# A change to a kernel

A Trainium2 kernel in raw Bass. Each change is traced through the code before it is run; then its result is given, and at the end why.

## The inputs

From the reference program:

~~~python
kernel_name = 'mk_flamingo_gated_d1_seqx_r8_3669c9'
~~~

The reference program's inputs, by name, type and shape:

~~~text
x: float32 [32, 128, 128]
ctx_1024: float32 [32, 120, 128]
mask_SxS2_ik0: int32 [128, 120]
g_xattn: float32 [1]
g_ffn: float32 [1]
L0_xattn_Wq: float32 [128, 128]
L0_xattn_bq: float32 [128]
L0_xattn_Wk: float32 [128, 128]
L0_xattn_bk: float32 [128]
L0_xattn_Wv: float32 [128, 128]
L0_xattn_bv: float32 [128]
L0_xattn_Wo: float32 [128, 128]
L0_xattn_bo: float32 [128]
L0_ffn_gate_w: float32 [128, 8]
L0_ffn_gate_b: float32 [8]
L0_ffn_w1: float32 [8, 128, 512]
L0_ffn_b1: float32 [8, 512]
L0_ffn_w2: float32 [8, 512, 128]
L0_ffn_b2: float32 [8, 128]
~~~

## The kernel

This version passes the check below. Parts that the changes do not touch are left out, as marked.

~~~python
from contextlib import ExitStack
import concourse.bass as bass
from concourse import mybir
F32 = mybir.dt.float32
F32R = mybir.dt.float32r
I32 = mybir.dt.int32
U32 = mybir.dt.uint32
ALU = mybir.AluOpType
ACT = mybir.ActivationFunctionType
AX_X = mybir.AxisListType.X
B, LQ, D = 32, 128, 128
LK = 120
NH, DK = 16, 8
NE, FF = 8, 512
NC = FF // 128
GB = 4
NG = B // GB
HG = 4
NHG = NH // HG
NP = GB * NHG
TOK = GB * LQ
KEYS = GB * LK
EPS = 1e-5
MASKED = -1e30
NR = GB * NG + 6
EXTRAS = {0: (("V", 0), ("Z", 1), ("RANK", -2)), 1: (("PROJ", -1), ("C", 1), None),
          2: (("K", 1), ("Q", 1), ("Z2", -1)), 3: (("GATE", -1), None, None)}
FIRST = ("Z", "C", "K", "Q", "V")
SB = (2, 2, 2, 2)
NB = len(SB)
SB0 = [sum(SB[:b]) for b in range(NB)]
LAST = [SB0[b] + SB[b] for b in range(NB)]
TS = 256
TH = TS // 128
NTB = [(2 * n * TOK + NE * (TS - 1)) // TS for n in SB]
N0 = [sum(NTB[:b]) for b in range(NB + 1)]
NTM = max(NTB)
CAP = max(SB) * TOK
NJ = CAP // TS
ROWS = NE * CAP + NE * TS
NZS = 2
W_B1 = FF + NC * D
W_B2 = W_B1 + NC
WROW = W_B2 + D
NW = 4
NZ = 6
ROUTE_1, ROUTE = 4, 17
R_COUNT = 10
R_POS = 13
NTAB, TAB_AT = 17, 11
NYG = 8
NPT = 8
ZROW = 8 * D
NIT = 48
LEAD = TH + 1
OPENING = ((-2, (0, 1)), (-1, (2,))) if TH == 2 else ((-1, (0, 1)),)
SUBS = [2 * TH * (n + 1) for n in NTB]
CA = NC // TH
PAIRS = 4
DRAIN_PAIRS = {32: 3, 33: 2, 34: 2, 35: 2, 36: 2, 37: 2}
NEVER = 10 ** 6
def round_plan():
    subs, pre, k = {}, {}, 0
    for b in range(NB):
        j, k = 0, max(k, GB * (LAST[b] + 1) + 3)
        if k < NR:
            pre[k - 1] = b
        while j < SUBS[b] and k < NR:
            n = 2 * DRAIN_PAIRS.get(k, PAIRS)
            subs[k] = [(b, i) for i in range(j, min(j + n, SUBS[b]))]
            j, k = j + n, k + 1
    return subs, pre
PLAN, PRE = round_plan()
ROUND_OF = {key: k for k, keys in PLAN.items() for key in keys}
PLANNED = [sum(1 for key in ROUND_OF if key[0] == b) for b in range(NB)]
FIRST_SUB = min(PLAN)
LAST_U = NHG * (FIRST_SUB - 1) + 1
STEPS = [(b, i) for b in range(NB) for i in [o[0] for o in OPENING] + list(range(SUBS[b] // 2))]
STEP = {key: m for m, key in enumerate(STEPS)}
LATE = B + 1
def rows_in(b, i):
    if i < 0:
        return dict(OPENING)[i]
    return (i + LEAD,) if i + LEAD < TH * NTB[b] else ()
def rows_out(i):
    return i - TH if i >= TH else None
ZT_THROUGH = [sum(1 for key in STEPS[:m + 1] if rows_in(*key)) for m in range(len(STEPS))]
YO_THROUGH = [sum(1 for key in STEPS[:m + 1] if rows_out(key[1]) is not None) for m in range(len(STEPS))]
STEP_OF_ROWS = {(b, q): m for m, (b, i) in enumerate(STEPS) for q in rows_in(b, i)}
def step_round(b, i):
    if i < 0:
        return min([k for k, c in PRE.items() if c == b], default=NEVER)
    return ROUND_OF.get((b, 2 * i + 1), NEVER)
LATE_STEP = min(m for m, key in enumerate(STEPS) if step_round(*key) >= LATE)
LATE_U = min(TH * N0[b] + i for b in range(NB) for i in range(TH * NTB[b]) if ROUND_OF.get((b, 2 * i), NEVER) >= LATE)
def late_step(m):
    return m >= LATE_STEP and (m - LATE_STEP) % 2 == 0
def late_u(a):
    return a >= LATE_U and (a - LATE_U) % 2 == 0
def prior(n, late):
    return max([m for m in (n - 1, n - 2) if m >= 0 and late(m) == late(n)], default=None)
def tile_of(n):
    b = max(b for b in range(NB) if N0[b] <= n)
    return b, n - N0[b]
def rows_of(q):
    b, i = tile_of(q // TH)
    return b, TH * i + q % TH
def in_u(n):
    return n % 2 == 1 and n <= LAST_U
def prior_t(n):
    return max([m for m in range(max(n - 3, 0), n) if in_u(m) == in_u(n)], default=-1)
NGATHER = 2 * B
COMBINE_EVERY = max(1, (SUBS[-1] - 16) // (2 * GB * SB0[-1]))
def sb_of(F):
    return max(b for b in range(NB) if SB0[b] <= F)
def entries_of(k):
    G, p = divmod(k, GB)
    found = []
    for one in EXTRAS[p]:
        F = G + one[1] if one else -1
        if one and (0 < F if one[0] in FIRST else 0 <= F) and F < NG:
            found.append((one[0], F))
        else:
            found.append(None)
    return found
def entry_order():
    order = [(name, 0) for name in FIRST]
    for k in range(NR):
        order += [key for key in entries_of(k) if key]
    return {key: n for n, key in enumerate(order)}
ENTRY = entry_order()
def at(group, per_group, k):
    return group * per_group + k
def wait(eng, sem, value):
    if value > 0:
        eng.wait_ge(sem, value)
def build(nc, x, ctx, mask, g_x, g_f, wq, bq, wk, bk, wv, bv, wo, bo, gate_w, gate_b, w1, b1, w2, b2,
          ident, sel, iota, hmask, out):
    with ExitStack() as es:
        def sb(name, shape, dt=F32):
            return es.enter_context(nc.sbuf_tensor(name, shape, dt))
        def ps(name):
            return es.enter_context(nc.psum_tensor(name, [128, 512], F32))
        def sem(name):
            return es.enter_context(nc.semaphore(name))
        zs = [nc.dram_tensor(f"zs{b}", [ROWS, D], F32, kind="Internal").ap() for b in range(NZS)]
        ys = [nc.dram_tensor(f"ys{b}", [NTB[b] * TS, D], F32, kind="Internal").ap() for b in range(NB)]
        wpk = nc.dram_tensor("wpk", [NE, 128, WROW], F32, kind="Internal").ap()
        b2d = nc.dram_tensor("b2d", [NE, D], F32, kind="Internal").ap()
        X = sb("X", [128, B, D])
        ctx_sb = sb("ctx_sb", [LK, B, D])
        I = sb("I", [128, 128])
        I_r = sb("I_r", [128, 128], F32R)
        iota_sb = sb("iota_sb", [128, NE])
        it_i = sb("it_i", [128, NIT], I32)
        it = sb("it", [128, NIT])
        tri_i = sb("tri_i", [128, 128], I32)
        tri = sb("tri", [128, 128], F32R)
        zero = sb("zero", [128, ZROW])
        one_f = sb("one_f", [128, 128])
        jt = sb("jt", [128, NJ])
        ones = sb("ones", [128, 128], F32R)
        ebase = sb("ebase", [128, NE])
        upto = sb("upto", [128, NE, NE])
        hm = sb("hm", [128, HG])
        mbias = sb("mbias", [128, LK])
        mb_r = sb("mb_r", [128, LK], F32R)
        mask_i = sb("mask_i", [128, LK], I32)
        mtmp = sb("mtmp", [128, 4])
        gx = sb("gx", [128, 1])
        gf = sb("gf", [128, 1])
        tx = sb("tx", [128, 1])
        tf = sb("tf", [128, 1])
        wq_sb = sb("wq_sb", [128, NHG, 32])
        wk_sb = sb("wk_sb", [128, NHG, 32])
        bq_raw = sb("bq_raw", [128, NHG])
        bk_raw = sb("bk_raw", [128, NHG])
        bqn = sb("bqn", [128, 1])
        bkn = sb("bkn", [128, 1])
        wv_sb = sb("wv_sb", [128, D])
        bv_sb = sb("bv_sb", [128, 1])
        bvb = sb("bvb", [128, 128])
        wo_sb = sb("wo_sb", [128, D])
        bo_sb = sb("bo_sb", [128, D])
        wg_sb = sb("wg_sb", [128, NE])
        bg_sb = sb("bg_sb", [128, NE])
        b2_sb = sb("b2_sb", [128, NE])
        b2t = sb("b2t", [NE, D])
        eps4 = sb("eps4", [128, GB])
        mhalf4 = sb("mhalf4", [128, GB])
        stat1 = sb("stat1", [128, GB, 6])
        mv1 = sb("mv1", [128, GB, 2])
        rstd1 = sb("rstd1", [128, 2, GB])
        stat2 = sb("stat2", [128, GB, 6])
        mv2 = sb("mv2", [128, GB, 2])
        rstd2 = sb("rstd2", [128, 2, GB])
        z1 = sb("z1", [128, GB, D])
        z2 = sb("z2", [128, 2, GB, D])
        z1T = sb("z1T", [128, TOK])
        cT = sb("cT", [128, KEYS])
        Q = sb("Q", [128, 2, TOK])
        Kb = sb("Kb", [128, 2, HG, KEYS])
        Kt = sb("Kt", [128, KEYS])
        Vm = sb("Vm", [LK, 2, GB * HG, NHG * (32 + DK)])
        oneV = sb("oneV", [LK, NHG, 32])
        nmax = sb("nmax", [128, 4, HG])
        P = sb("P", [128, 4, HG, LK])
        PT = sb("PT", [LK, NPT, HG * LQ])
        orec = sb("orec", [128, LQ])
        OT = sb("OT", [128, TOK])
        xb = sb("xb", [128, GB, D])
        z2T = sb("z2T", [128, TOK])
        gs = sb("gs", [128, GB, NE])
        tot = sb("tot", [128, NE])
        top = sb("top", [128, GB, 8])
        idx = sb("idx", [128, GB, 8], U32)
        idxf = sb("idxf", [128, GB, 2])
        diff = sb("diff", [128, GB])
        ediff = sb("ediff", [128, GB])
        esum = sb("esum", [128, GB])
        prec = sb("prec", [128, GB])
        pw = sb("pw", [128, NG, 2, GB])
        hot = sb("hot", [128, NG, 2, GB, NE])
        Mh = sb("Mh", [128, GB, NE], F32R)
        CU = sb("CU", [128, B + NB, NE], F32R)
        pe8 = sb("pe8", [128, GB, NE])
        pm = sb("pm", [128, 2, GB, NE])
        posf = sb("posf", [128, NG, 2, GB])
        st8 = sb("st8", [128, NE])
        corr = sb("corr", [128, NE])
        hcor = sb("hcor", [128, max(SB) * 2 * GB, NE])
        ycor = sb("ycor", [128, max(SB) * 2 * GB])
        ysum = sb("ysum", [128, max(SB) * 2 * GB])
        ypos = sb("ypos", [128, NG, 2, GB], U32)
        posu = sb("posu", [128, NG, 2, GB], U32)
        tcmp = sb("tcmp", [128, NE, NJ])
        nt8 = sb("nt8", [128, NE])
        tend = sb("tend", [128, NE, NE])
        end8 = sb("end8", [128, NE])
        icmp = sb("icmp", [128, NTM, NE])
        imul = sb("imul", [128, NTM, NE])
        exf = sb("exf", [128, NTM])
        stf = sb("stf", [128, NTM])
        rowa = sb("rowa", [128, NTM])
        rowt = sb("rowt", [128, NTM])
        tab = sb("tab", [128, NB, 2, NTM], I32)
        wbuf = sb("wbuf", [128, NW, WROW])
        zin = sb("zin", [128, NZ, TH, D])
        zT = sb("zT", [128, 2, TS])
        H = sb("H", [128, 2, NC, TS])
        yo = sb("yo", [128, 2, TH, D])
        yg = sb("yg", [128, NYG, D])
        spare = sb("spare", [128, 1])
        Sb = [ps(f"S{g}") for g in range(NHG)]
        Tb = ps("T")
        Eb = ps("E")
        Ob = ps("O")
        Ub = ps("U")
        in_first = sem("in_first")
        in_const = sem("in_const")
        in_x = [sem(f"in_x{r}") for r in range(2)]
        in_ctx = [sem(f"in_ctx{r}") for r in range(3)]
        b2t_done = sem("b2t_done")
        b2d_done = sem("b2d_done")
        wpk_done = sem("wpk_done")
        zs_clear = [sem(f"zs_clear{b}") for b in range(NZS)]
        out_done = sem("out_done")
        prep_dve = sem("prep_dve")
        prep_pool = sem("prep_pool")
        tanh_done = sem("tanh_done")
        const_done = sem("const_done")
        bvo_ready = sem("bvo_ready")
        e_ready = sem("e_ready")
        e_free = sem("e_free")
        s_ready = sem("s_ready")
        s_free = sem("s_free")
        ln1_step = sem("ln1_step")
        rstd1_done = sem("rstd1_done")
        z1_done = sem("z1_done")
        max_done = sem("max_done")
        t_ready = sem("t_ready")
        pt_act = sem("pt_act")
        pt_dve = sem("pt_dve")
        pv_done = sem("pv_done")
        kb_done = sem("kb_done")
        o_free = sem("o_free")
        orec_done = sem("orec_done")
        xb_done = sem("xb_done")
        ln2_step = sem("ln2_step")
        rstd2_done = sem("rstd2_done")
        z2_done = sem("z2_done")
        b2p_ready = sem("b2p_ready")
        route_step = sem("route_step")
        ediff_done = sem("ediff_done")
        pw_step = sem("pw_step")
        table_step = sem("table_step")
        tot_read = sem("tot_read")
        scat = [sem(f"scat{r}") for r in range(2)]
        w_in = [sem(f"w_in{r}") for r in range(NW)]
        z_in = [sem(f"z_in{r}") for r in range(NZ)]
        zt_done = sem("zt_done")
        u_ready = sem("u_ready")
        h_done = sem("h_done")
        y_ready = sem("y_ready")
        yo_done = sem("yo_done")
        y_out = [sem(f"y_out{r}") for r in range(2)]
        yg_in = [sem(f"yg_in{r}") for r in range(NYG)]
        comb_done = sem("comb_done")
        block = es.enter_context(nc.Block())
        N_FIRST = 16 * 8
        N_CONST = 16 * 10
        N_WPK = 16 * (NE + 3)
        X_PARTS = ((GB, 2 * GB), (2 * GB, B))
        C_PARTS = ((0, GB), (GB, 2 * GB), (2 * GB, B))
        def group_x(G):
            return X[:, G * GB:(G + 1) * GB, :]
        def batch_x(G, i):
            return X[:, G * GB + i, :]
        def bank(*key):
            return Sb[ENTRY[key]] if ENTRY[key] < NHG else Eb
        def ready(eng, *key):
            eng.wait_ge(e_ready, ENTRY[key] + 1)
        def freed(eng, *key):
            eng.wait_ge(e_free, ENTRY[key] + 1)
        def copied(eng, n):
            if n >= 0:
                eng.wait_ge(pt_act if n % NHG >= 2 else pt_dve, 2 * (n // NHG) + n % 2 + 1)
        def t_bank(n):
            return Ub if in_u(n) else Tb
        def u_bank(a):
            return Tb if late_u(a) else Ub
        def y_bank(m):
            return Sb[0] if late_step(m) else Ob
        def stores_before(b, i, r):
            return sum(1 for n in range(N0[b] + i) if n % 2 == r)
        def gathers_before(b):
            return 2 * GB * SB0[b]
        @block.sync
        def _(sp):
            sp.dma_start(X[:, 0:GB, :], x[0:GB].rearrange("b q d -> q b d")).then_inc(in_first, 16)
            sp.dma_start(I[:], ident).then_inc(in_first, 16)
            for dst, src in ((wk_sb[:], wk[:, :, 0:32]), (bk_raw[:], bk), (wq_sb[:], wq[:, :, 0:32]), (bq_raw[:], bq),
                             (hm[:], hmask), (wv_sb[:], wv)):
                sp.dma_start(dst, src).then_inc(in_first, 16)
            b0, b1_ = C_PARTS[0]
            sp.dma_start(ctx_sb[:, b0:b1_, :], ctx[b0:b1_].rearrange("b k d -> k b d")).then_inc(in_ctx[0], 16)
            sp.dma_start(mask_i[:], mask).then_inc(in_const, 16)
            for dst, src in ((gx, g_x), (gf, g_f), (bo_sb, bo), (bg_sb, gate_b), (iota_sb, iota)):
                sp.dma_start(dst[:], src.partition_broadcast(128)).then_inc(in_const, 16)
            for dst, src in ((wo_sb[:], wo), (bv_sb[:], bv), (wg_sb[:], gate_w), (b2_sb[:], b2)):
                sp.dma_start(dst, src).then_inc(in_const, 16)
            for r, (b0, b1_) in enumerate(X_PARTS):
                sp.dma_start(X[:, b0:b1_, :], x[b0:b1_].rearrange("b q d -> q b d")).then_inc(in_x[r], 16)
                c0, c1 = C_PARTS[r + 1]
                sp.dma_start(ctx_sb[:, c0:c1, :], ctx[c0:c1].rearrange("b k d -> k b d")).then_inc(in_ctx[r + 1], 16)
            sp.wait_ge(prep_pool, 3)
            for b in range(NZS):
                sp.dma_start(zs[b].rearrange("(p n r) d -> p n (r d)", p=128, r=ZROW // D),
                             zero[:].unsqueeze(1).broadcast_to((128, ROWS // 128 * D // ZROW, ZROW))).then_inc(zs_clear[b], 16)
                if b == 0:
                    sp.dma_start(wpk[:, :, 0:FF], w1).then_inc(wpk_done, 16)
                    for e in range(NE):
                        sp.dma_start(wpk[e, :, FF:W_B1].rearrange("p (c d) -> p c d", c=NC),
                                     w2[e].rearrange("(c p) d -> p c d", p=128)).then_inc(wpk_done, 16)
                    sp.dma_start(wpk[:, :, W_B1:W_B2].rearrange("e p c -> p e c"),
                                 b1.rearrange("p (e c) -> p e c", e=NE)).then_inc(wpk_done, 16)
                    sp.wait_ge(b2t_done, 1)
                    sp.dma_start(b2d, b2t[:]).then_inc(b2d_done, 16)
                    sp.wait_ge(b2d_done, 16)
                    sp.dma_start(wpk[:, :, W_B2:WROW].rearrange("e p d -> p e d"),
                                 b2d.partition_broadcast(128)).then_inc(wpk_done, 16)
            def load_w(n):
                b, i = tile_of(n)
                if i == 0:
                    sp.wait_ge(table_step, NTAB * b + TAB_AT)
                wait(sp, yo_done, TH * (n - NW + 1))
                e = sp.value_load(tab[0:1, b, 1, i:i + 1], min_val=0, max_val=NE - 1)
                sp.dma_start(wbuf[:, n % NW, :], wpk[bass.ds(e, 1)].squeeze(0)).then_inc(w_in[n % NW], 16)
            def load_z(n):
                b, i = tile_of(n)
                if i == 0:
                    for q in range(2):
                        sp.wait_ge(scat[q], 16 * 2 * GB * ((LAST[b] + 1 - q) // 2))
                if n >= NZ:
                    c, j = tile_of(n - NZ)
                    sp.wait_ge(zt_done, ZT_THROUGH[STEP_OF_ROWS[c, TH * j + TH - 1]])
                row = sp.value_load(tab[0:1, b, 0, i:i + 1], min_val=0, max_val=ROWS - TS)
                sp.dma_start(zin[:, n % NZ, :, :], zs[b % NZS][bass.ds(row, TS)].rearrange("(h p) d -> p h d", p=128)
                             ).then_inc(z_in[n % NZ], 16)
            def store(b, i):
                n = N0[b] + i
                sp.wait_ge(yo_done, TH * (n + 1))
                sp.dma_start(ys[b][i * TS:(i + 1) * TS].rearrange("(h p) d -> p h d", p=128),
                             yo[:, n % 2, :, :]).then_inc(y_out[n % 2], 16)
            def result(G):
                sp.wait_ge(comb_done, 2 * GB * (G + 1))
                sp.dma_start(out[G * GB:(G + 1) * GB].rearrange("b q d -> q b d"), group_x(G)).then_inc(out_done, 16)
            sp.wait_ge(wpk_done, N_WPK)
            w_next = z_next = 0
            for b in range(NB):
                for i in range(-1, NTB[b]):
                    if i >= 0:
                        store(b, i)
                    known = N0[b + 1]
                    if b + 1 < NB and ROUND_OF.get((b, 2 * TH * (i + 2) - 1), NEVER) > GB * (LAST[b + 1] + 1) + 1:
                        known = N0[b + 2]
                    if i >= 0 or b == 0:
                        while w_next < min(N0[b] + i + 1 + NW, known):
                            load_w(w_next)
                            w_next += 1
                        while z_next < min(N0[b] + i + 1 + NZ, known):
                            load_z(z_next)
                            z_next += 1
            for G in range(NG):
                result(G)
            sp.wait_ge(out_done, 16 * NG)
        @block.tensor
        def _(pe):
            mm = nc.tensor.matmul
            def entry(*key):
                if ENTRY[key] >= len(FIRST):
                    pe.wait_ge(e_free, ENTRY[key])
                return bank(*key)
            def z_entry(G):
                a = entry("Z", G)
                pe.wait_ge(z1_done, G + 1)
                for i in range(GB):
                    last = nc.tensor.transpose(a[:, i * LQ:(i + 1) * LQ], z1[:, i, :], I[:])
                last.then_inc(e_ready, 1)
            def c_entry(G):
                a = entry("C", G)
                pe.wait_ge(in_ctx[min(G, 2)], 16)
                for i in range(GB):
                    last = nc.tensor.transpose(a[:, i * LK:(i + 1) * LK], ctx_sb[:, G * GB + i, :], I[0:LK, 0:LK])
                last.then_inc(e_ready, 1)
            def k_entry(G):
                a = entry("K", G)
                freed(pe, "C", G)
                mm(a[:, 0:KEYS], wk_sb[:].rearrange("p g r -> p (g r)"), cT[:], start=True, stop=True).then_inc(e_ready, 1)
            def q_entry(G):
                a = entry("Q", G)
                freed(pe, "Z", G)
                mm(a[:], wq_sb[:].rearrange("p g r -> p (g r)"), z1T[:], start=True, stop=True).then_inc(e_ready, 1)
            def v_entry(G):
                a = entry("V", G)
                freed(pe, "C", G)
                for i in range(GB):
                    last = mm(a[0:LK, i * D:(i + 1) * D], cT[:, i * LK:(i + 1) * LK], wv_sb[:], start=True, stop=True)
                last.then_inc(e_ready, 1)
            def add_mask(n):
                if n < NHG:
                    freed(pe, "Q", 0)
                else:
                    pe.wait_ge(s_free, n - NHG + 1)
                mm(Sb[n % NHG][:, 0:HG * LK].rearrange("p (j k) -> p j k", j=HG), I_r[:],
                   mb_r[:].unsqueeze(1).broadcast_to((128, HG, LK)), start=True, stop=False)
            def scores(k):
                G, i = divmod(k, GB)
                if i == 0:
                    freed(pe, "Q", G)
                    pe.wait_ge(kb_done, G + 1)
                for g in range(NHG):
                    r = slice(32 * g, 32 * g + 32)
                    mm(Sb[g][:, 0:HG * LK].rearrange("p (j k) -> p j k", j=HG), Q[r, G % 2, i * LQ:(i + 1) * LQ],
                       Kb[r, G % 2, :, i * LK:(i + 1) * LK], start=False, stop=True,
                       tile_position=(32 * g, 0)).then_inc(s_ready, 1)
            def transposes(n):
                pe.wait_ge(s_free, n + 1)
                copied(pe, prior_t(n))
                for j in range(HG):
                    last = nc.tensor.transpose(t_bank(n)[0:LK, j * LQ:(j + 1) * LQ], P[:, n % 4, j, :], I[:])
                last.then_inc(t_ready, 1)
            begun = {"batches": 0, "step": None}
            def steps_read():
                if begun["step"] is not None:
                    wait(pe, yo_done, YO_THROUGH[begun["step"]])
                    wait(pe, zt_done, ZT_THROUGH[begun["step"]])
            def values(k):
                G, i = divmod(k, GB)
                copied(pe, NHG * k + 1)
                copied(pe, NHG * k + NHG - 1)
                if i == 0:
                    freed(pe, "V", G)
                pe.wait_ge(o_free, k + 1)
                steps_read()
                for g in range(NHG):
                    for j in range(HG):
                        mm(Ob[32 * j:32 * j + 32, 0:LQ], Vm[:, G % 2, i * HG + j, 32 * g:32 * g + 32],
                           PT[:, (NHG * k + g) % NPT, j * LQ:(j + 1) * LQ],
                           start=(g == 0), stop=(g == NHG - 1), tile_position=(0, 32 * j))
            def sums(k):
                steps_read()
                begun["batches"] = k + 1
                for g in range(NHG):
                    for j in range(HG):
                        last = mm(Ob[32 * j:32 * j + 32, LQ:2 * LQ], oneV[:, g, :],
                                  PT[:, (NHG * k + g) % NPT, j * LQ:(j + 1) * LQ],
                                  start=(g == 0), stop=(g == NHG - 1), tile_position=(0, 32 * j))
                last.then_inc(pv_done, 1)
            def proj_entry(G):
                a = entry("PROJ", G)
                pe.wait_ge(o_free, at(G, GB, GB) + 1)
                for i in range(GB):
                    last = mm(a[:, i * D:(i + 1) * D], OT[:, i * LQ:(i + 1) * LQ], wo_sb[:], start=True, stop=True)
                last.then_inc(e_ready, 1)
            def z2_entry(F):
                a = entry("Z2", F)
                pe.wait_ge(z2_done, F + 1)
                for i in range(GB):
                    last = nc.tensor.transpose(a[:, i * LQ:(i + 1) * LQ], z2[:, F % 2, i, :], I[:])
                last.then_inc(e_ready, 1)
            def gate_entry(F):
                a = entry("GATE", F)
                freed(pe, "Z2", F)
                for i in range(GB):
                    last = mm(a[:, i * NE:(i + 1) * NE], z2T[:, i * LQ:(i + 1) * LQ], wg_sb[:], start=True, stop=True)
                last.then_inc(e_ready, 1)
            def rank_entry(F):
                a, c0 = entry("RANK", F), F * GB + sb_of(F)
                pe.wait_ge(route_step, at(F, ROUTE, R_COUNT))
                mm(a[:, 0:GB * NE], tri[:], Mh[:].rearrange("p i e -> p (i e)"), start=True, stop=False)
                last = mm(a[:, 0:GB * NE], ones[:], CU[:, c0:c0 + GB, :].rearrange("p i e -> p (i e)"), start=False,
                          stop=True)
                if F + 1 in LAST:
                    last = mm(a[:, GB * NE:(GB + 1) * NE], ones[:], CU[:, c0 + GB, :], start=True, stop=True)
                last.then_inc(e_ready, 1)
            entries = {"Z": z_entry, "C": c_entry, "K": k_entry, "Q": q_entry, "V": v_entry, "PROJ": proj_entry,
                       "Z2": z2_entry, "GATE": gate_entry, "RANK": rank_entry}
            def first_product(b, i):
                n, a = N0[b] + i // TH, TH * N0[b] + i
                pe.wait_ge(w_in[n % NW], 16 * (n // NW + 1))
                pe.wait_ge(zt_done, ZT_THROUGH[STEP_OF_ROWS[b, TH * (i // TH) + TH - 1]])
                before = prior(a, late_u)
                if before is not None:
                    pe.wait_ge(h_done, CA * (before + 1))
                if a == 0:
                    copied(pe, LAST_U)
                if a == LATE_U:
                    copied(pe, NHG * B - 1)
                for c in range(CA):
                    h = i % TH * CA + c
                    last = mm(u_bank(a)[:, c * TS:(c + 1) * TS], wbuf[:, n % NW, h * 128:(h + 1) * 128],
                              zT[:, n % 2, :], start=True, stop=True)
                last.then_inc(u_ready, 1)
            def y_step(b, i):
                m = STEP[b, i]
                y = y_bank(m)
                before = prior(m, late_step)
                if before is not None:
                    wait(pe, yo_done, YO_THROUGH[before])
                    wait(pe, zt_done, ZT_THROUGH[before])
                if m == LATE_STEP:
                    pe.wait_ge(s_free, NHG * B)
                if not late_step(m):
                    pe.wait_ge(o_free, begun["batches"] + 1)
                    begun["step"] = m
                q = rows_out(i)
                if q is not None:
                    n, h = N0[b] + q // TH, q % TH
                    pe.wait_ge(h_done, NC * (n + 1))
                    for c in range(NC):
                        last = mm(y[:, 2 * 128:3 * 128], H[:, n % 2, c, h * 128:(h + 1) * 128],
                                  wbuf[:, n % NW, FF + c * D:FF + (c + 1) * D], start=(c == 0), stop=(c == NC - 1))
                for q in rows_in(b, i):
                    n, h = N0[b] + q // TH, q % TH
                    c0 = 3 if i != OPENING[0][0] else 2 + (TH * N0[b] + q) % 2
                    pe.wait_ge(z_in[n % NZ], 16 * (n // NZ + 1))
                    last = nc.tensor.transpose(y[:, c0 * 128:(c0 + 1) * 128], zin[:, n % NZ, h, :], I[:])
                last.then_inc(y_ready, 1)
            def pair(keys):
                for b, j in keys:
                    i, q = divmod(j, 2)
                    if q == 1:
                        y_step(b, i)
                    elif i < TH * NTB[b]:
                        first_product(b, i)
            def round_(k):
                ks = PLAN.get(k, [])
                old, new = 0 <= k - 1 < B, k + 1 < B
                first, second, third = entries_of(k)
                if old:
                    transposes(NHG * k - 1)
                if first:
                    entries[first[0]](first[1])
                if old:
                    values(k - 1)
                for g in range(NHG - 1):
                    pair(ks[2 * g:2 * g + 2])
                    if new:
                        add_mask(NHG * (k + 1) + g)
                    if k < B:
                        transposes(NHG * k + g)
                if old:
                    sums(k - 1)
                pair(ks[6:7])
                if second:
                    entries[second[0]](second[1])
                pair(ks[7:8])
                if k in PRE:
                    for i, _ in OPENING:
                        y_step(PRE[k], i)
                if third:
                    entries[third[0]](third[1])
                if new:
                    add_mask(NHG * (k + 1) + NHG - 1)
                    scores(k + 1)
            pe.wait_ge(in_first, N_FIRST)
            z_entry(0)
            c_entry(0)
            pe.wait_ge(prep_dve, 3)
            k_entry(0)
            q_entry(0)
            v_entry(0)
# ... lines 614 to 631 left out
        def _(act):
            def exps(n):
                act.wait_ge(max_done, n + 1)
                wait(act, t_ready, n - 3)
                a = Sb[n % NHG]
                for j in range(HG):
                    ins = nc.scalar.activation(P[:, n % 4, j, :], a[:, j * LK:(j + 1) * LK], ACT.Exp,
                                               bias=nmax[:, n % 4, j:j + 1])
                ins.then_inc(s_free, 1)
            def copy_pt(n):
                act.wait_ge(t_ready, n + 1)
                wait(act, pv_done, n // NHG - 1)
                nc.scalar.copy(PT[:, n % NPT, :], t_bank(n)[0:LK, :]).then_inc(pt_act, 1)
# ... lines 645 to 660 left out
            def hidden(b, i):
                n, a = N0[b] + i // TH, TH * N0[b] + i
                act.wait_ge(u_ready, a + 1)
                if n >= 2:
                    c, j = tile_of(n - 2)
                    act.wait_ge(y_ready, STEP[c, TH * (j + 1) + TH - 1] + 1)
                for c in range(CA):
                    h = i % TH * CA + c
                    nc.scalar.activation(H[:, n % 2, h, :], u_bank(a)[:, c * TS:(c + 1) * TS], ACT.Relu,
                                         bias=wbuf[:, n % NW, W_B1 + h:W_B1 + h + 1]).then_inc(h_done, 1)
            def pair(keys):
                for b, j in keys:
                    i, q = divmod(j, 2)
                    if q == 0 and i < TH * NTB[b]:
                        hidden(b, i)
# ... lines 676 to 713 left out
        def _(pool):
            def rstd(mv, r, done, G):
                nc.gpsimd.tensor_tensor(r[:, 0, :], mv[:, :, 1], eps4[:], ALU.add).then_inc(done, 1)
                pool.wait_ge(done, at(G, 2, 1))
                nc.gpsimd.tensor_tensor(r[:, 1, :], r[:, 0, :], mhalf4[:], ALU.pow).then_inc(done, 1)
            def normalise(dst, G, mv, r, done, r_done):
                pool.wait_ge(r_done, at(G, 2, 2))
                for i in range(GB):
                    ins = nc.gpsimd.tensor_scalar(dst[:, i, :], batch_x(G, i), mv[:, i, 0:1], r[:, 1, i:i + 1],
                                                  ALU.subtract, ALU.mult)
                ins.then_inc(done, 1)
            def masked_keys(G):
                freed(pool, "K", G)
                if G >= 2:
                    pool.wait_ge(s_ready, NP * (G - 1))
                for j in range(HG):
                    ins = nc.gpsimd.tensor_scalar(Kb[:, G % 2, j, :], Kt[:], hm[:, j:j + 1], None, ALU.mult)
                ins.then_inc(kb_done, 1)
            def residual_base(G):
                if G >= 1:
                    freed(pool, "PROJ", G - 1)
                nc.gpsimd.tensor_tensor(xb[:], group_x(G), bo_sb[:].unsqueeze(1).broadcast_to((128, GB, D)),
                                        ALU.add).then_inc(xb_done, 1)
            def scatter(F, part, parts):
                if part == 0:
# ... lines 739 to 741 left out
                    elif F in SB0:
                        for q in range(NZ):
                            pool.wait_ge(z_in[q], 16 * sum(1 for n in range(N0[b - NZS + 1]) if n % NZ == q))
                    pool.wait_ge(z2_done, F + 1)
                    pool.wait_ge(route_step, at(F, ROUTE, R_POS))
# ... lines 747 to 753 left out
            def gather(n):
                i, k = divmod(n, 2)
                b = sb_of(i // GB)
                if n == 2 * GB * SB0[b]:
                    pool.wait_ge(table_step, NTAB * (b + 1))
                    for q in range(2):
                        pool.wait_ge(y_out[q], 16 * stores_before(b, NTB[b], q))
                wait(pool, comb_done, n - NYG + 1)
                nc.gpsimd.indirect_dma_start(
                    out=yg[:, n % NYG, :], out_offset=None, in_=ys[b],
                    in_offset=bass.IndirectOffsetOnAxis(ap=ypos[:, i // GB, k, i % GB:i % GB + 1], axis=0),
                ).then_inc(yg_in[n % NYG], 16)
            def round_(k):
                G, p = divmod(k, GB)
                F = G - 2 if p else G - 3
# ... lines 769 to 816 left out
        def _(dve):
            v = nc.vector
            def apart():
                v.memset(spare[0:1, :], 0.0)
            def stats(stat, mv, G, step):
                for i in range(GB):
                    ins = v.bn_stats(stat[:, i, :], batch_x(G, i))
                ins.then_inc(step, 1)
                dve.wait_ge(step, at(G, 2, 1))
                apart()
                for i in range(GB):
                    ins = v.bn_aggr(mv[:, i, :], stat[:, i, :])
                ins.then_inc(step, 1)
            def values_in(G):
                if G == 0:
                    freed(dve, "Q", 0)
                ready(dve, "V", G)
                a = bank("V", G)
                ins = v.tensor_copy(Vm[:, G % 2, :, :].rearrange("p b (g c) -> p (b g) c", g=NHG)[:, :, 0:DK],
                                    a[0:LK, :].rearrange("p (h d) -> p h d", d=DK))
                ins.then_inc(e_free, 1)
            def keys_in(G):
                ready(dve, "K", G)
                wait(dve, kb_done, G)
                v.tensor_scalar(Kt[:], bank("K", G)[:, 0:KEYS], bkn[:, 0:1], None, ALU.add).then_inc(e_free, 1)
            def z2_in(F):
                ready(dve, "Z2", F)
                v.tensor_copy(z2T[:], bank("Z2", F)[:]).then_inc(e_free, 1)
            def row_max(n):
                dve.wait_ge(s_ready, n + 1)
                if n >= 4:
                    dve.wait_ge(s_free, n - 3)
                v.tensor_reduce(nmax[:, n % 4, :], Sb[n % NHG][:, 0:HG * LK].rearrange("p (j k) -> p j k", j=HG),
                                AX_X, ALU.max, negate=True).then_inc(max_done, 1)
            def copy_pt(n):
                dve.wait_ge(t_ready, n + 1)
                wait(dve, pv_done, n // NHG - 1)
                v.tensor_copy(PT[:, n % NPT, :], t_bank(n)[0:LK, :]).then_inc(pt_dve, 1)
            def unload(k):
                dve.wait_ge(pv_done, k + 1)
                G, i = divmod(k, GB)
                v.reciprocal(orec[:], Ob[:, LQ:2 * LQ]).then_inc(orec_done, 1)
                dve.wait_ge(orec_done, k + 1)
                if i == 0 and G >= 1:
                    ready(dve, "PROJ", G - 1)
                v.tensor_tensor(OT[:, i * LQ:(i + 1) * LQ], Ob[:, 0:LQ], orec[:], ALU.mult).then_inc(o_free, 1)
            def residual(G):
                ready(dve, "PROJ", G)
                dve.wait_ge(xb_done, G + 1)
                v.tensor_tensor(group_x(G), bank("PROJ", G)[:].rearrange("p (i d) -> p i d", i=GB), xb[:],
                                ALU.add).then_inc(e_free, 1)
            def route(F, part):
                count = [(0, 0, ROUTE_1, R_COUNT, R_COUNT, R_POS)[part]]
                def then(ins, needed=True):
                    count[0] += 1
                    ins.then_inc(route_step, 1)
                    if needed:
                        dve.wait_ge(route_step, at(F, ROUTE, count[0]))
# ... lines 875 to 924 left out
            def table(b):
                NT, BG = NTB[b], SB[b]
                count = [0]
                def then(ins, needed=True):
                    count[0] += 1
                    ins.then_inc(table_step, 1)
                    if needed:
                        dve.wait_ge(table_step, NTAB * b + count[0])
# ... lines 933 to 946 left out
                then(v.tensor_reduce(stf[:, 0:NT], imul[:, 0:NT, :], AX_X, ALU.add))
                then(v.scalar_tensor_tensor(rowa[:, 0:NT], exf[:, 0:NT], float(CAP // TS), it[:, 0:NT], ALU.mult, ALU.add))
                then(v.tensor_scalar(tab[:, b, 1, 0:NT], exf[:, 0:NT], float(NE - 1), None, ALU.min), False)
                then(v.tensor_tensor(rowt[:, 0:NT], rowa[:, 0:NT], stf[:, 0:NT], ALU.subtract))
                then(v.tensor_scalar(tab[:, b, 0, 0:NT], rowt[:, 0:NT], float(TS), float(TS), ALU.mult, ALU.add))
                then(v.tensor_tensor(st8[:], end8[:], nt8[:], ALU.subtract))
                then(v.scalar_tensor_tensor(corr[:], st8[:], float(TS), ebase[:], ALU.mult, ALU.subtract))
                gs_of = slice(SB0[b], SB0[b] + BG)
                m = BG * 2 * GB
# ... lines 956 to 961 left out
            def y_step(b, i):
# ... lines 963 to 966 left out
                if rows:
                    n, h = N0[b] + rows[-1] // TH, rows[-1] % TH
                    wait(dve, u_ready, TH * (n - 1))
                    if len(rows) == 2 and TH == 2:
# ... lines 971 to 977 left out
                if q is not None:
                    n, h = N0[b] + q // TH, q % TH
                    wait(dve, y_out[n % 2], 16 * stores_before(b, q // TH, n % 2))
                    v.tensor_tensor(yo[:, n % 2, h, :], y[:, 2 * 128:3 * 128], wbuf[:, n % NW, W_B2:WROW],
                                    ALU.add).then_inc(yo_done, 1)
            def step(keys):
                for b, j in keys:
                    i, q = divmod(j, 2)
                    if q == 1:
                        y_step(b, i)
            def combine(m):
                i, k = divmod(m, 2)
                G, r = divmod(i, GB)
                dve.wait_ge(yg_in[m % NYG], 16 * (m // NYG + 1))
                if k:
                    dve.wait_ge(comb_done, m)
                v.scalar_tensor_tensor(batch_x(G, r), yg[:, m % NYG, :], pw[:, G, k, r:r + 1], batch_x(G, r),
                                       ALU.mult, ALU.add).then_inc(comb_done, 1)
# ... lines 996 to 1040 left out
            def made(ins, needed=True):
                done[0] += 1
                ins.then_inc(prep_dve, 1)
                if needed:
                    dve.wait_ge(prep_dve, done[0])
# ... lines 1046 to 1070 left out
            made(v.tensor_scalar(tri[:], tri_i[:], 0.0, None, ALU.is_gt), False)
            v.tensor_scalar(ebase[:], it[:, 0:NE], float(CAP), float(TS), ALU.mult, ALU.add)
            v.tensor_scalar(jt[:], it[:, 0:NJ], float(TS), None, ALU.mult)
            made(v.tensor_tensor(upto[:], it[:, 0:NE].unsqueeze(1).broadcast_to((128, NE, NE)),
                                 it[:, 0:NE].unsqueeze(2).broadcast_to((128, NE, NE)), ALU.is_le))
# ... lines 1076 to 1095 left out
def kernel(x, ctx_1024, mask_SxS2_ik0, g_xattn, g_ffn, L0_xattn_Wq, L0_xattn_bq, L0_xattn_Wk, L0_xattn_bk,
# ... lines 1097 to 1103 left out
    def stacked(w):
        return np.ascontiguousarray(np.transpose(np.asarray(w)[rows], (2, 0, 1)))
    def stacked_bias(b):
        return np.ascontiguousarray(np.asarray(b)[rows].T)
# ... lines 1108 to 1127 left out
    for name, v in arrays.items():
        named[f"in_{name}"] = v
        args.append(nc.dram_tensor(f"in_{name}", v.shape, mybir.dt.from_np(v.dtype), kind="ExternalInput").ap())
    out = nc.dram_tensor("out_0", (B, LQ, D), F32, kind="ExternalOutput").ap()
# ... lines 1132 to 1135 left out
~~~

## The check

Each version is built for the chip and then run in the instruction-level simulator with its race detector on. The run must end, and the outputs must be finite and agree with the reference within bounds. A version can fail by a data race, a semaphore race, a deadlock, NaN or inf, wrong values, a read of memory that it has not written, or a refusal by the build. The simulator fills memory that was never written with NaN and refuses most reads of bytes that still belong to an earlier tile.

## Change 1, to the kernel above

~~~diff
--- before.py
+++ after.py
@@ -30,7 +30,7 @@
 NB = len(SB)
 SB0 = [sum(SB[:b]) for b in range(NB)]
 LAST = [SB0[b] + SB[b] for b in range(NB)]
-TS = 256
+TS = 128
 TH = TS // 128
 NTB = [(2 * n * TOK + NE * (TS - 1)) // TS for n in SB]
 N0 = [sum(NTB[:b]) for b in range(NB + 1)]
@@ -42,8 +42,8 @@
 W_B1 = FF + NC * D
 W_B2 = W_B1 + NC
 WROW = W_B2 + D
-NW = 4
-NZ = 6
+NW = 5
+NZ = 8
 ROUTE_1, ROUTE = 4, 17
 R_COUNT = 10
 R_POS = 13
~~~

### Trace

1. Hunks.
   - Hunk 1: `TS` 256→128, so `TH` 2→1. This reaches `NTB`, `NJ`, `ROWS`, `LEAD`, `OPENING`, `SUBS`, `CA`, the round plan, the shapes of `zin`, `zT`, `H`, `yo`, `tab`, `tcmp`, `icmp`, and the DRAM tensors `zs`, `ys`.
   - Hunk 2: `NW` 4→5 and `NZ` 6→8. This reaches slots of `wbuf` and `zin`, and semaphores `w_in`, `z_in`.

2. Constants by hand.
   - `NTB` = (2048 + 8·127)//128 = 23 per block (15 before). `N0` = 0, 23, 46, 69, 92.
   - `CAP` = 1024, `NJ` = 8, `ROWS` = 9216. The clear needs 128·9·8 = 9216 rows, which matches.
   - `NIT` = 48 covers 23. `LEAD` = 2, `OPENING` = ((-1, (0, 1)),), `SUBS` = 48 each, `CA` = 4.

3. Does a first product still fit its bank? `u_bank(a)[:, c * TS:(c + 1) * TS]` with c up to 3 ends at column 512. That is exactly one 2 KiB bank of fp32, the limit the Trainium skill's PSUM page gives for a matmul output. It fits.

4. Space. `wbuf` grows by 1156·4 = 4624 B per partition. `H` falls 4096, `zin` 2048, `zT` 1024 and `yo` 1024, while the small tables grow by about 1 KiB. The sum falls. Three semaphores are added, to about 74; the core has 256, of which some are reserved.

5. Ring slots. `wait(sp, yo_done, TH * (n - NW + 1))` gives n − 4 at `NW` = 5, so tiles 0..n−5 are finished, including the last user of slot n % 5. `load_z(8)` waits for `ZT_THROUGH[STEP_OF_ROWS[0, 0]]`, the transposed copy of tile 0, the last user of slot 0. Both reuses are ordered.

6. `zT` and `H`. At step i the row is i + 2, and `wait(dve, u_ready, TH * (n - 1))` covers products 0..i of the block, so slot n % 2 is free. `hidden` for tile n waits for `STEP[c, j + 1]` with j the index of n−2; `rows_out(j + 1)` is j, so that second product has read its `H` slot. The DVE copy for the opening is partly left out (`y_step`).

7. Round plan.
   - Block 0: k = 4·(2+1)+3 = 15, `PRE[14]` = 0. Eight subs per round over 48 subs fill rounds 15 to 20. Key (0, 47) is in round 20.
   - Block 1: k = max(21, 4·5+3) = 23, `PRE[22]` = 1, rounds 23 to 28.
   - Block 2: starts at 31; rounds 31–37 take 8, 6, 4, 4, 4, 4, 4. Block 3 is unplanned.
   - With 64 subs the old block 0 filled rounds 15 to 22.

8. Late banks. Round 33 starts at sub 14 of block 2, so `LATE_U` = 53 and `LATE_STEP` = 58. `copied(pe, NHG * B - 1)` and `pe.wait_ge(s_free, NHG * B)` guard the first uses of `Tb` and `Sb[0]`.

9. Sync queue, whose load limit depends on the plan. Does it always load a block's first tiles before storing that block? The loop reads `known = N0[b + 1]`, raised to `N0[b + 2]` only if `ROUND_OF.get((b, 2 * TH * (i + 2) - 1), NEVER) > GB * (LAST[b + 1] + 1) + 1`.
   - b = 0, i = −1: loads tiles 0–4 into `wbuf` and 0–7 into `zin`.
   - b = 0, i = 10: key (0, 23), round 17; bound 4·5+1 = 21; `known` = 23. After `store(0, 10)`, `w_next` becomes 16.
   - b = 0, i = 22 (last): key (0, 47), round 20. 20 > 21 is false, so `known` = 23, and `w_next` and `z_next` stop at 23.
   - Under the old constants, i = 14 gave key (0, 63), round 22 > 21, so `known` covered block 1.

10. Continue to b = 1. At i = −1 there is no store, and the loads are guarded by `if i >= 0 or b == 0:`, which is false. At i = 0, `store(1, 0)` runs before any load and does `sp.wait_ge(yo_done, TH * (n + 1))` with n = 23, so it waits for 24.

11. Can `yo_done` reach 24? Tile 23 needs `first_product(1, 0)`, which waits `w_in[3]` ≥ 16·5 = 80. Loads of slot 3 so far are tiles 3, 8, 13, 18, totalling 64. The opening `y_step(1, -1)` even earlier waits `z_in[23 % 8]` = `z_in[7]` ≥ 48, while tiles 7 and 15 gave 32. Only `load_w` and `load_z` on this sync queue issue those loads, and the queue sits in the store's wait. The cycle is closed: sync waits for `yo_done`, the tensor queue waits for `z_in`, and the load lies behind sync's wait.

12. Weighing. The cycle follows from static Python numbers and holds on every schedule. No printed line shows an earlier race: the rings, banks and space checked above close. The unseen DVE and Pool lines cannot issue the missing loads. The forecast is that block 0 runs through and the kernel then stops for ever in round 22 at block 1's opening.

Verdict before the run: it deadlocks (chance of passing: 3 in 100).

### Result

The version deadlocked.

~~~text
DeadlockException: Deadlock detected!
simulate(): machine quiescent with 11 timeline(s) still parked — deadlock:
  Core 0: PE waits for SP, SP waits for DVE, DVE waits for PE.
  Core 0: PE is stuck at I-5358 (Matmult, kernel.py:568): z_in7 (Sem157) is 32 and must be >= 48. SP I-928 (DMACopy, kernel.py:388) would add 16, but comes 37 instructions after I-820, where SP is stuck; 8 more instructions would add to it.
  Core 0: SP is stuck at I-820 (DMACopy, kernel.py:393): yo_done (Sem162) is 23 and must be >= 24. DVE I-10798 (TensorTensor, kernel.py:981) would add 1, but comes 31 instructions after I-10752, where DVE is stuck; 68 more instructions would add to it.
  Core 0: DVE is stuck at I-10752 (EventSemaphore, just before kernel.py:973): y_ready (Sem161) is 25 and must be >= 26. PE I-5360 (Matmult, kernel.py:568) would add 1, but comes 1 instruction after I-5358, where PE is stuck; 74 more instructions would add to it.
  Core 0: ACT is stuck at I-8233 (EventSemaphore, just before kernel.py:644): t_ready (Sem126) is 91 and must be >= 92. PE I-5378 (Matmult, kernel.py:471) would add 1, but comes 16 instructions after I-5358, where PE is stuck; 36 more instructions would add to it.
  Core 0: PL is
~~~

## Trying a fix

Steps 9 to 11 found it: SP's `yo_done` 23 of 24 is `store(1, 0)`, PE's `z_in7` 32 of 48 the missing load. Block 2 would meet it too, with round 28 against 29. Loads must precede each block's first store; the `i >= 0 or b == 0` guard prevents that.

~~~diff
--- before.py
+++ after.py
@@ -405,11 +405,10 @@
                     if b + 1 < NB and ROUND_OF.get((b, 2 * TH * (i + 2) - 1), NEVER) > GB * (LAST[b + 1] + 1) + 1:
                         known = N0[b + 2]
-                    if i >= 0 or b == 0:
-                        while w_next < min(N0[b] + i + 1 + NW, known):
-                            load_w(w_next)
-                            w_next += 1
-                        while z_next < min(N0[b] + i + 1 + NZ, known):
-                            load_z(z_next)
-                            z_next += 1
+                    while w_next < min(N0[b] + i + 1 + NW, known):
+                        load_w(w_next)
+                        w_next += 1
+                    while z_next < min(N0[b] + i + 1 + NZ, known):
+                        load_z(z_next)
+                        z_next += 1
             for G in range(NG):
                 result(G)
~~~

At i = -1 of block 1 the queue now loads tiles 23 to 27 into `wbuf` and 23 to 30 into `zin`. Their slot waits need block 0 only, whose stores are already issued, so waiting for the table and scatters holds back no store. Block 2 is covered alike, and block 3's loads are already issued. The remaining risk is a second fault in the left-out DVE copies or the final drain, which the stop hid; it weighs modestly. Chance of passing: 82 in 100.

The patched version passed the check.

The run passes, so with loads at i = -1 every wait is met. It tested both hunks together and neither alone, and the patched version was not run on a chip. The patch cures the fault and keeps the whole change. The `known` bound could be mended instead. The forecast's "block 3's loads are already issued" holds only for its first 5 tiles in `wbuf` and 8 in `zin`.

## Why change 1 failed

One queue issues its waits and loads in program order, so a block's first loads must stand ahead of its first store. The rule is the code's own. Before the change the bound itself gave that order: key (0, 63) fell in round 22, past 21, and block 1's last key in round 30, past 29. A chip would hang too; the Trainium skill's page on hangs names unsatisfiable semaphore waits as a cause.

The trace in hindsight. Step 9 decided it, and steps 10 and 11 closed the cycle. The failing run also confirms round 22: `t_ready` at 91 equals transposes 0 to 90, and 90 is the last of the four (87 to 90) that round 22 issues. `y_ready` at 25 is block 0's one opening plus 24 steps. Step 6 left the DVE opening copy in `y_step` open, and step 12 spoke for unseen DVE and Pool lines. The pass of the patched version bears both out. It also runs through the late banks of step 8, which the failing run did not reach; the slot reuse of step 5 had already taken place in block 0 of the failing run, where `z_in7` at 32 counts two loads of one slot. The space finding of step 4 holds on recount.

To carry over. When a change alters how many rounds a block takes, recompute every lookahead condition that compares a planned round with a bound, at each block's last trip, and check that the loads which the next block's first store depends on still precede that store on the queue that issues both.
